# A change to a kernel

A Trainium2 kernel in raw Bass. Each change is traced through the code before it is run; then its result is given, and at the end why.

## The inputs

From the reference program:

~~~python
kernel_name = 'mk_audio_tower_d1_tok_audfeat768_r4_b19ad9'
~~~

The reference program's inputs, by name, type and shape:

~~~text
x: float32 [32, 125, 192]
L0_tok_w: float32 [192, 1]
L0_tok_b: float32 [1]
L0_attn_w_qkv: float32 [576, 192]
L0_attn_b_qkv: float32 [576]
L0_attn_w_proj: float32 [192, 192]
L0_attn_b_proj: float32 [192]
L0_attn_sw_qkv: float32 [576]
L0_attn_sw_proj: float32 [192]
L0_attn_s_a1: float32 [1]
L0_attn_s_attn: float32 [1]
L0_attn_s_a2: float32 [1]
L0_attn_s_a3: float32 [1]
L0_ffn_scale: float32 [192]
L0_ffn_gate_w: float32 [16, 192]
L0_ffn_gate_b: float32 [16]
L0_ffn_w1: float32 [16, 192, 384]
L0_ffn_b1: float32 [16, 384]
L0_ffn_w2: float32 [16, 192, 192]
L0_ffn_b2: float32 [16, 192]
~~~

## The kernel

This version passes the check below. Parts that the changes do not touch are left out, as marked.

~~~python
from contextlib import ExitStack
import numpy as np
import concourse.bass as bass
from concourse import mybir
ALU = mybir.AluOpType
ACT = mybir.ActivationFunctionType
AX = mybir.AxisListType.X
F32 = mybir.dt.float32
F16 = mybir.dt.float16
BF16 = mybir.dt.bfloat16
I8 = mybir.dt.int8
I16 = mybir.dt.int16
I32 = mybir.dt.int32
U16 = mybir.dt.uint16
B, N, C = 32, 125, 192
KEEP = 88
H, DH = 12, 16
E, FF = 16, 192
T = B * KEEP
TT = T // 128
NQ = B // 4
NT = 3 * NQ
MAIN = 96
TAIL = 32
HC = 3
CA, CB = 128, C - 128
XS = 16.0
WS = 64.0
# ... lines 29 to 34 left out
def audio_tower(nc, x, tok_w, tok_b, w_qkv, b_qkv, w_proj, b_proj, sw_qkv, sw_proj, s_a1, s_attn,
                s_a2, s_a3, ffn_scale, gate_w, gate_b, w1, b1, w2, b2, out):
    ctx = ExitStack()
    with ctx:
# ... lines 39 to 45 left out
        base_dram = nc.dram_tensor("base_rows", (T, C), F32, kind="Internal").ap()
        arena = sb("arena", [128, B * C], F32)
# ... lines 48 to 69 left out
        xsel = sb("xsel", [128, NT, C], F32)
        w1s = sb("w1s", [128, 4, E, 2 * FF], F16)
        w2s = sb("w2s", [128, 4, E, C], F16)
        tT = sb("tT", [128, 3, T], F16)
        tE = sb("tE", [128, T], F16)
# ... lines 75 to 84 left out
        S_ratio = sb("S_ratio", [128, H, KEEP], U16)
        S_rb = sb("S_rb", [128, H, KEEP], BF16)
        S_p = sb("S_p", [128, H, KEEP], I16)
# ... lines 88 to 95 left out
        WA = sb("WA", [128, 768 + C], F16)
        WD = sb("WD", [128, 768 + C], F16)
# ... lines 98 to 100 left out
        idh = sb("idh", [128, 128], F16)
# ... lines 102 to 112 left out
        one_row = sb("one_row", [128, 1], F32)
# ... lines 114 to 124 left out
        mv = sb("mv", [128, NT, 2], F32)
        mv2 = sb("mv2", [128, NT, 2], F32)
        rs = sb("rs", [128, 6, NT], F32)
        b2s = sb("b2s", [MAIN, C], F16)
        stage_in = [stage, tT[:, :, :].rearrange("p a b -> p (a b)").bitcast(F32)[:, 0:3072].rearrange("p (e x) -> p e x", e=2)]
        w_nat = tE[0:MAIN, :].bitcast(F32)[:, 0:6 * C].rearrange("p (j c) -> p j c", j=6)
# ... lines 131 to 133 left out
        w_wide = pTs[0:MAIN, :, :].rearrange("p a b -> p (a b)").bitcast(F16).rearrange("p (j c) -> p j c", j=6)
# ... lines 135 to 145 left out
        aw = [carve([2, 2 * FF], F16, 2) for _ in range(2)]
        aT = [carve([2, 384], F16, 2) for _ in range(2)]
# ... lines 148 to 152 left out
        tw = pTs[:, :, :].rearrange("p a b -> p (a b)")[:, 0:3 * 2 * C].bitcast(F16).rearrange("p (i c) -> p i c", i=3)
        used[0] = 0
        based = [carve([3, C], F32, 4) for _ in range(2)]
        flat = stage[:, :, :].rearrange("p a b -> p (a b)")
        offs = [0]
        def cut(width):
            offs[0] += TT * width
            return flat[:, offs[0] - TT * width:offs[0]].rearrange("p (t w) -> p t w", t=TT)
# ... lines 161 to 164 left out
        fwide = S_sq[:, :, :].rearrange("p a b -> p (a b)")[:, 0:TT * 48].bitcast(F16).rearrange("p (t r) -> p t r", t=TT)
        extra = sb("extra", [128, 3 * E + C], F32)
        stb = sb("stb", [128, NT, 6], F32)
        pS = pb("pS", [128, 4, 512], F32)
        pP = pb("pP", [128, 2, 1024], BF16)
        pO = pb("pO", [128, 512], F32)
        pX = pb("pX", [128, 512], F32)
        proj_ps = pP[:, 1, 512:896].bitcast(F32)
        s_all = pS[:, :, 0:HC * KEEP]
        u_all = S_u[:, :, :].rearrange("p (j c) m -> p j (c m)", j=4)
        xsel_ps = [pS[:, 2 * i:2 * i + 2, :].rearrange("p b (t c) -> p (b t) c", t=2)[:, 0:3, 0:C] for i in range(2)]
        bc_ps = [pO[:, 0:4 * N].rearrange("p (b n) -> p b n", b=4), pX[:, 0:4 * N].rearrange("p (b n) -> p b n", b=4)]
        wT_ps = [pP[:, i, :].bitcast(F16) for i in range(2)]
        wpT_ps = pS[:, 3, :].bitcast(BF16)[:, 0:HC * C].rearrange("p (c n) -> p c n", c=HC)
        xT_ps = pX[:, 0:C].bitcast(F16).rearrange("p (k n) -> p k n", k=3)
        v_ps = pX[0:MAIN, 0:2 * C].rearrange("p (b c) -> p b c", b=2)
        first_ps = [pX] + [pS[:, j, :] for j in range(4)] + [pO]
# ... lines 182 to 188 stand in the diff
        names = """tok_loaded small_loaded pads_zeroed nat_loaded nat8 nat_wide zeroed wt_ps wt_done consts
            iota_ready masks_ready
            scored score_ready diag_ready bcast tied ranked picked gathered evac_x stat_a stat_b var1 root1 rstd1
            norm1 high1 low1 pool_steps xT_tail xr_filled xr_drained qk_cast v_8 v_cast
# ... lines 193 to 199 stand in the diff
            h_ready g_done l_done gs_ready a_ready hi_ready lo_ready aT_filled aTs_ready mm2_done
            res_ready""".split()
        s = {n: sem(n) for n in names}
        x_loaded = [sem(f"x_loaded{i}") for i in range(4)]
        stage_loaded = [sem(f"stage_loaded{i}") for i in range(2)]
        base_loaded = [sem(f"base_loaded{i}") for i in range(2)]
        out_stored = [sem(f"out_stored{i}") for i in range(2)]
        base_saved = [sem(f"base_saved{i}") for i in range(2)]
# ... lines 208 to 213 left out
        def tile_slots(eng, slot):
# ... lines 215 to 219 left out
            for st in range(15, NT + 3):
                slot(st, st, st // 3)
        def pair_slots(eng, slot):
            for st in range(16):
                slot(st, st, 0)
            with eng.Fori(1, TT // 2) as i:
                for st in range(16):
                    slot(st + 16, i * 16 + st, i)
            for st in range(16, 19):
                slot(st + 16 * (TT // 2 - 1), 8 * TT + st - 16, TT // 2)
        block = ctx.enter_context(nc.Block())
        @block.sync
        def _(sp):
            def small(dst, src):
                sp.dma_start(dst, src, allow_slow_non_contiguous=True).then_inc(s["small_loaded"], 16)
            sp.dma_start(wtok[:, :], tok_w.rearrange("c o -> o c").partition_broadcast(N) if False else
                         tok_w.rearrange("c o -> (o c)").partition_broadcast(N)).then_inc(s["tok_loaded"], 16)
            for g in range(4):
                sp.dma_start(x_in[:, 8 * g:8 * g + 8, :],
# ... lines 239 to 241 left out
            sp.dma_start(w_nat, w_qkv.rearrange("(j p) c -> p j c", p=MAIN)).then_inc(s["nat_loaded"], 16)
            sp.dma_start(wp_nat, w_proj.rearrange("(j p) c -> p j c", p=MAIN)).then_inc(s["nat_loaded"], 16)
# ... lines 244 to 250 left out
            sp.wait_ge(s["pads_zeroed"], 2)
# ... lines 252 to 255 left out
            sp.wait_ge(s["extra_zero"], 1)
            gT = gate_w.rearrange("e c -> c e")
            for dst, src in ((extra[:, 0:E], gT[0:CA]), (extra[0:CB, E:2 * E], gT[CA:C]),
                             (extra[64:64 + CB, E:2 * E], gT[CA:C]),
# ... lines 260 to 263 left out
                sp.dma_start(dst, src, allow_slow_non_contiguous=True).then_inc(s["extra_loaded"], 16)
            def load_pair(r, e):
                st, two = stage_in[r], bass.ds(e, 2)
                loads = [(st[:, :, 0:384], w1[two, 0:CA, :]), (st[:, :, 768:960], w2[two, 0:CA, :])]
                for p in (0, 64):
                    loads += [(st[p:p + CB, :, 384:768], w1[two, CA:C, :]), (st[p:p + CB, :, 960:1152], w2[two, CA:C, :])]
                for dst, src in loads:
                    sp.dma_start(dst, src.rearrange("e k f -> k e f")).then_inc(stage_loaded[r], 16)
                for p in (64, 96):
                    sp.dma_start(st[p:p + 1, :, 1152:1536], b1[two, :].unsqueeze(0)).then_inc(stage_loaded[r], 16)
            sp.wait_ge(s["zeroed"], 7)
            for r in range(2):
                load_pair(r, 2 * r)
            with sp.Fori(1, E // 4) as i:
                for r in range(2):
                    sp.wait_ge(s["stage_low"], i * 20 + 10 * (r - 1))
                    load_pair(r, i * 4 + 2 * r)
            for q in range(NQ):
                r = q % 2
                sp.wait_ge(s["base_ready"], 3 * (q + 1))
                row = 4 * KEEP * q
                sp.dma_start(base_dram[row:row + 3 * KEEP].rearrange("(i p) c -> p i c", p=KEEP),
                             based[r][0:KEEP, :, :]).then_inc(base_saved[r], 16)
                row += 3 * KEEP
                sp.dma_start(base_dram[row:row + 64].rearrange("(i p) c -> p i c", p=TAIL),
# ... lines 289 to 296 stand in the diff
                sp.dma_start(base_in[r], base_dram[bass.ts(t, 128), :]).then_inc(base_loaded[r], 16)
            def store(r, t, count):
                sp.wait_ge(s["res_ready"], count)
                sp.dma_start(out_rows[bass.ts(t, 128), :], res[r]).then_inc(out_stored[r], 16)
            for r in range(2):
                sp.sem_inc(out_stored[r], 16)
                load_base(r, r)
            with sp.Fori(0, TT // 2 - 1) as i:
# ... lines 305 to 307 left out
            for r in range(2):
                store(r, TT - 2 + r, TT - 1 + r)
            for r in range(2):
                sp.wait_ge(out_stored[r], 16 * TT // 2 + 16)
        @block.gpsimd
        def _(pool):
# ... lines 314 to 316 left out
            for t in (idf, idh, idb):
# ... lines 318 to 321 left out
            for t in (idf, idh, idb):
# ... lines 323 to 328 left out
            for t in (WA, WD, stage[:, :, 1152:1536], stage_in[1][:, :, 1152:1536], vq[0], vq[1], wp_wide):
                pool.memset(t[tuple([slice(None)] * len(t.shape))], 0.0).then_inc(s["zeroed"], 1)
            def low_extra():
                pool.wait_ge(s["extra_high"], 4)
                for done, (dst, a, b) in enumerate(((gws[:, 1, :], extra[:, 0:E], gws[:, 0, :]),
                                                    (gws[0:CB, 3, :], extra[0:CB, E:2 * E], gws[0:CB, 2, :]),
# ... lines 335 to 338 left out
            def low_expert(m, e, r, half):
                st, done = stage_in[r][:, half, :], m * 10 + 5 * half
                pool.wait_ge(s["stage_high"], m * 3 + 3)
                for k_, (rows, kind, ws, at, width) in enumerate(((slice(0, 128), 0, w1s, 0, 384), (slice(0, CB), 2, w1s, 384, 384),
                                                                  (slice(96, 128), 3, w1s, 1152, 384), (slice(0, 128), 0, w2s, 768, C),
                                                                  (slice(0, CB), 2, w2s, 960, C))):
# ... lines 345 to 359 left out
            for g in range(NQ + 3):
                if g < NQ:
# ... lines 362 to 393 left out
            def slot(st, n, q):
                i, rn = st % 3, (st // 3 + 1) % 2
                if 2 <= st <= NT + 1:
# ... lines 397 to 401 left out
                if st == 22:
                    pool.wait_ge(s["nat8"], 8)
                    pool.wait_ge(s["oq_ready"], n - 1)
                    pool.memset(tE[64:128, :], 0.0).then_inc(s["te_ones"], 1)
                    for m, p in enumerate((64, 96)):
                        pool.wait_ge(s["te_ones"], m + 1)
                        pool.memset(tE[p:p + 1, :], XS).then_inc(s["te_ones"], 1)
                    pool.wait_ge(s["te_ones"], 3)
                if i == 0 and st < NT:
                    for half in range(2):
                        low_expert(q, q * 2 + half, st // 3 % 2, half)
                if st // 3 + 1 < NQ:
# ... lines 414 to 418 left out
                if i == 2 and st // 3 + 2 < NQ:
                    low_x(q + 2)
            tile_slots(pool, slot)
            for q in range(NQ):
                pool.wait_ge(s["scaled2"], q + 1)
                pool.wait_ge(s["high2"], q + 1)
                low_halves(pool, tw, ts_, s["low2"])
            pool.wait_ge(s["te_ones"], 3)
            pool.wait_ge(s["fw_high"], 2)
            pool.tensor_tensor(fwide[:, :, 32:32 + E], fw2[:, :, :], fwide[:, :, 0:E],
                               ALU.subtract).then_inc(s["fw_low"], 1)
        @block.scalar
        def _(act):
            act.wait_ge(s["zeroed"], 7)
            act.wait_ge(s["nat8"], 8)
            act.activation(w_wide[:, :, 0:C], w_i8, ACT.Copy).then_inc(s["nat_wide"], 1)
            act.activation(w_wide[:, :, C:256], w_i8[:, :, CA:C], ACT.Copy).then_inc(s["nat_wide"], 1)
            for j in range(2):
                act.activation(wp_wide[:, j, :, 0:DH], wp_i8[:, j, :].rearrange("p (h d) -> p h d", d=DH),
                               ACT.Copy).then_inc(s["nat_wide"], 1)
            act.wait_ge(s["wt_ps"], 3)
            for dst, src in ((WA, wT_ps[0]), (WD, wT_ps[1])):
                act.activation(dst[:, 0:768].rearrange("p (g d) -> p g d", d=32)[:, :, 0:DH],
                               src[:, 0:2 * C].rearrange("p (g d) -> p g d", d=DH), ACT.Copy).then_inc(s["wt_done"], 1)
                act.activation(dst[:, 768:768 + C], src[:, 2 * C:3 * C], ACT.Copy).then_inc(s["wt_done"], 1)
            act.activation(WpT[:, :, :], wpT_ps, ACT.Copy).then_inc(s["wt_done"], 1)
            def high_extra():
                act.wait_ge(s["extra_scaled"], 1)
                for dst, src in ((gws[:, 0, :], extra[:, 0:E]), (gws[:, 2, :], extra[:, E:2 * E]),
                                 (gws[64:128, 3, :], extra[64:128, 2 * E:3 * E]), (b2s[:, :], extra[0:MAIN, 3 * E:])):
                    act.activation(dst, src, ACT.Copy).then_inc(s["extra_high"], 1)
            def high_bias(m, e, r):
                act.wait_ge(s["bias_scaled"], m + 1)
                act.activation(w1s[64:128, 3, bass.ds(e, 2), :], stage_in[r][64:128, :, 1152:1536],
                               ACT.Copy).then_inc(s["stage_high"], 1)
                act.wait_ge(s["stage_scaled"], m + 1)
                act.activation(w2s[:, 0:4:2, bass.ds(e, 2), :].rearrange("p k e f -> p e k f"),
                               stage_in[r][:, :, 768:1152].rearrange("p e (k f) -> p e k f", k=2),
                               ACT.Copy).then_inc(s["stage_high"], 1)
            def high_w1(e, r):
                act.activation(w1s[:, 0:4:2, bass.ds(e, 2), :].rearrange("p k e f -> p e k f"),
                               stage_in[r][:, :, 0:768].rearrange("p e (k f) -> p e k f", k=2),
                               ACT.Copy).then_inc(s["stage_high"], 1)
            for q in range(NQ):
                act.wait_ge(s["gathered"], q + 1)
# ... lines 464 to 481 stand in the diff
                act.wait_ge(s["norm1"], 3 * q + 3)
                act.activation(xw[:, :, 0:C], xn[:, :, :], ACT.Copy).then_inc(s["high1"], 1)
            def quant_qk(q, c, bank=pX):
                act.wait_ge(s["xr_filled"], 11 * q + (4 + c))
                if c == 0:
                    act.wait_ge(s["qk_cast"], 6 * q)
                act.activation(qk8[:, c, :], bank[:, 0:384], ACT.Identity, scale=qkA[:, c:c + 1],
                               bias=qkB[:, c:c + 1]).then_inc(s["xr_drained"], 1)
            def quant_scores(n):
                act.wait_ge(s["scores_ready"], n + 1)
                act.activation(u_all, s_all, ACT.Identity, scale=k(K_UQ)).then_inc(s["u_ready"], 1)
            act.wait_ge(s["consts"], 1)
            high_x(0)
            for c in range(6):
                quant_qk(0, c, first_ps[c])
            high_x(1)
            quant_scores(0)
            def slot(st, n, q):
                i, nxt = st % 3, st // 3 + 1 < NQ
                if st < NT:
                    act.wait_ge(s["w_ready"], n + 1)
                    act.wait_ge(s["pow_ready"], n)
# ... lines 504 to 529 stand in the diff
                        act.wait_ge(s["o_ready"], n - 1)
                    act.activation(pTs[0:KEEP, 0:8, :].rearrange("p h n -> p (h n)"), pP[0:KEEP, 0, :],
                                   ACT.Copy).then_inc(s["pTs_ready"], 1)
                    act.wait_ge(s["pT_ready"], 2 * n)
# ... lines 534 to 550 stand in the diff
            tile_slots(act, slot)
            act.wait_ge(s["var2"], 1)
# ... lines 553 to 563 stand in the diff
            act.wait_ge(s["fw_zero"], 1)
            for col in (0, 64):
                act.activation(fwide[:, :, col:col + E], fw2[:, :, :], ACT.Copy).then_inc(s["fw_high"], 1)
            for g in range(3):
                act.wait_ge(s["fwT_filled"], g + 1)
                m = min(8, TT - 8 * g)
                act.activation(fwT[:, 1024 * g:1024 * g + 128 * m], fwT_psum[g][:, 0:128 * m],
                               ACT.Copy).then_inc(s["fwT_ready"], 1)
            def pair(st, p, it):
                r = st % 2
                if 1 <= st <= 8 * TT:
# ... lines 575 to 577 left out
                    act.activation(aw[1 - r][:, :, 0:FF], act_f, ACT.Copy).then_inc(s["hi_ready"], 1)
                if st < 8 * TT:
# ... lines 580 to 583 left out
                if 2 <= st <= 8 * TT + 1:
# ... lines 585 to 587 left out
                    act.activation(aT[r], aT_ps[r], ACT.Copy).then_inc(s["aTs_ready"], 1)
            pair_slots(act, pair)
        @block.vector
        def _(dve):
            chain = [0]
            def link(ins):
                chain[0] += 1
                ins.then_inc(s["dve_chain"], 1)
                dve.wait_ge(s["dve_chain"], chain[0])
            dve.wait_ge(s["tok_loaded"], 16)
            for b in range(B):
# ... lines 599 to 602 left out
                dve.tensor_tensor_reduce(junk[b % 10], x_in[:, b, :], wtok[:, :], 1.0, 0.0, ALU.mult, ALU.add,
# ... lines 604 to 606 left out
            dve.tensor_scalar(scoreb[:, :], score[:, :], sc[0:N, 0:1], None, ALU.add).then_inc(s["score_ready"], 1)
# ... lines 608 to 614 left out
            def constants():
# ... lines 616 to 626 left out
                link(dve.tensor_tensor(k(K_X), kf[:, 13:14], kf[:, 16:17], ALU.add))
                link(dve.reciprocal(k(K_IX), k(K_X)))
                link(dve.tensor_scalar(k(K_GB), k(K_IX), -0.5, 0.5, ALU.mult, ALU.add))
# ... lines 630 to 638 left out
                link(dve.memset(one_row[:, :], 0.0))
                for p in (64, 96):
                    link(dve.memset(one_row[p:p + 1, :], 1.0))
                link(dve.tensor_scalar(one_ws[:, :], one_row[:, :], WS, None, ALU.mult))
# ... lines 643 to 649 left out
                dve.tensor_scalar(extra[:, :], extra[:, :], WS, None, ALU.mult).then_inc(s["extra_scaled"], 1)
                dve.memset(kf[:, 20:21], 0.0).then_inc(s["consts"], 1)
            def stats_x(q):
                dve.wait_ge(s["evac_x"], q + 1)
                for i in range(3):
# ... lines 655 to 657 left out
                    dve.bn_stats(st6[:, i, :], xsel[:, n, :]).then_inc(s["stat_a"], 1)
# ... lines 659 to 663 left out
            for g in range(NQ):
# ... lines 665 to 671 left out
                for j in range(4):
                    b = 4 * g + j
                    dve.wait_ge(s["tied"], b + 1)
                    dve.scalar_tensor_tensor(junk[5 + b % 5][:, 0:N], bc_ps[g % 2][0:N, j, :], scoreb[:, b:b + 1],
                                             junk[b % 5][:, 0:N], ALU.is_gt, ALU.add,
# ... lines 677 to 681 left out
            for q in range(NQ - 4, NQ):
                stats_x(q)
            dve.wait_ge(s["stat_b"], NT)
            dve.tensor_scalar(rs[:, 0, :], mv[:, :, 1], LN_EPS, None, ALU.add).then_inc(s["var1"], 1)
            dve.wait_ge(s["root1"], 1)
            link(dve.reciprocal(rs[:, 2, :], rs[:, 1, :]))
            link(dve.tensor_scalar(rs[:, 3, :], rs[:, 2, :], XS, None, ALU.mult))
            def norm_x(q):
                for i in range(3):
                    if i == 0:
                        dve.wait_ge(s["low1"], 2 * q)
                    dve.tensor_scalar(xn[:, i, :], xsel[:, 3 * q + i, :], mv[:, 3 * q + i, 0:1],
                                      rs[:, 3, bass.ds(3 * q + i, 1)], ALU.subtract, ALU.mult).then_inc(s["norm1"], 1)
# ... lines 695 to 703 left out
            def quant_v(q, h, first):
# ... lines 705 to 707 left out
                dve.tensor_tensor(v8[0:MAIN, 2 * h:2 * h + 2, :], vacc[0:MAIN],
                                  vB[0:MAIN, :].unsqueeze(1).broadcast_to([MAIN, 2, C]), ALU.add).then_inc(s["v_8"], 1)
            dve.wait_ge(s["gathered"], NQ)
# ... lines 711 to 717 left out
            def slot(st, n, q):
                i, nxt = st % 3, st // 3 + 1 < NQ
                m = n - 3
                if st < NT:
# ... lines 722 to 727 left out
                    dve.scalar_tensor_tensor(S_w[:, :, :], S_u[:, :, :], k(K_C),
                                             negmx[:, :].unsqueeze(2).broadcast_to([128, H, KEEP]), ALU.add,
                                             ALU.add).then_inc(s["w_ready"], 1)
                if st >= 3:
                    dve.wait_ge(s["proj_ready"], n - 2)
# ... lines 733 to 738 stand in the diff
                    dve.wait_ge(s["y_ready"], n)
                    dve.wait_ge(s["sum1_ready"], n)
                    if st >= 2:
                        dve.wait_ge(s["rb_ready"], n - 1)
                    dve.tensor_tensor(S_ratio[:, :, :], S_sq[:, :, :], esum1[:, :].unsqueeze(2).broadcast_to([128, H, KEEP]),
# ... lines 744 to 753 left out
                if nxt and i == 0:
                    evac_xT(q + 1, 1)
                if st >= 3:
                    dve.wait_ge(s["pr_a"], n - 2)
                    dve.tensor_tensor(pr8[:, :], pr[:, :], pB[:, :], ALU.add).then_inc(s["pr_b"], 1)
                if st < NT:
                    dve.wait_ge(s["g_ready"], n + 1)
                    dve.wait_ge(s["sq_ready"], n)
                    dve.scalar_tensor_tensor(S_rho[:, :, :], S_g[:, :, :], k(K_X), S_w[:, :, :], ALU.mult,
                                             ALU.subtract).then_inc(s["rho_ready"], 1)
                    dve.wait_ge(s["e_ready"], n)
# ... lines 765 to 778 stand in the diff
                if st >= 3:
                    dve.wait_ge(s["pr_b"], n - 2)
                    dve.scalar_tensor_tensor(xsel[:, m, :], pr8[:, :], sc[:, 4:5], xsel[:, m, :], ALU.mult,
                                             ALU.add).then_inc(s["resid"], 1)
                if nxt and i == 2:
                    quant_v(q + 1, 1, False)
                if i == 2 and st // 3 + 2 < NQ:
                    norm_x(q + 2)
                if st >= 3:
                    dve.wait_ge(s["resid"], n - 2)
                    dve.bn_stats(stb[:, m, :], xsel[:, m, :]).then_inc(s["stats2"], 1)
                if st < NT:
# ... lines 791 to 794 left out
                    dve.scalar_tensor_tensor(S_e[:, :, :], S_sq[:, :, :], k(K_KK), S_pow[:, :, :].bitcast(BF16), ALU.add,
# ... lines 796 to 798 left out
                    dve.tensor_reduce(esum[:, :], S_e[:, :, :], AX, ALU.add).then_inc(s["sum_ready"], 1)
# ... lines 800 to 803 left out
            dve.wait_ge(s["stats2"], NT)
            for n in range(NT):
                ins = dve.bn_aggr(mv2[:, n, :], stb[:, n, :])
            link(ins)
            mean, var = mv2[:, :, 0], mv2[:, :, 1]
            dve.tensor_scalar(rs[:, 0, :], var, LN_EPS, None, ALU.add).then_inc(s["var2"], 1)
            dve.wait_ge(s["root2"], 1)
            link(dve.reciprocal(rs[:, 2, :], rs[:, 1, :]))
            link(dve.tensor_tensor(rs[:, 3, :], var, rs[:, 2, :], ALU.mult))
            link(dve.tensor_tensor(rs[:, 3, :], rs[:, 3, :], rs[:, 2, :], ALU.mult))
            dve.tensor_scalar(rs[:, 3, :], rs[:, 3, :], LN_EPS, None, ALU.add).then_inc(s["ssq2"], 1)
            dve.wait_ge(s["root2"], 2)
# ... lines 816 to 822 stand in the diff
                    n = 3 * q + i
                    dve.wait_ge(s["tT_filled"], n + 1)
                    at = 4 * KEEP * q + KEEP * i
                    dve.tensor_copy(tT[:, :, at:at + KEEP], tT_ps[n % 2][:, :, 0:KEEP]).then_inc(s["tT_drained"], 1)
                    at = 4 * KEEP * q + 3 * KEEP + TAIL * i
# ... lines 828 to 840 stand in the diff
                    n = 3 * q + i
                    dve.tensor_scalar(tn[:, i, :], xsel[:, n, :], mv2[:, n, 0:1], rs[:, 5, n:n + 1], ALU.subtract,
                                      ALU.mult).then_inc(s["norm2"], 1)
                dve.wait_ge(s["norm2"], 3 * q + 3)
                if q:
                    dve.wait_ge(s["low2"], 2 * q)
                    dve.wait_ge(s["high2"], q)
                dve.tensor_tensor(ts_[:, :, :], tn[:, :, :], fsc[:, :].unsqueeze(1).broadcast_to([128, 3, C]),
                                  ALU.mult).then_inc(s["scaled2"], 1)
                if q:
                    evac_tT(q - 1)
            evac_tT(NQ - 1)
            dve.wait_ge(s["scaled2"], NQ)
            dve.wait_ge(s["norm2"], NT)
            dve.wait_ge(s["stage_low"], 5 * E)
            dve.memset(fwide[:, :, :], 0.0).then_inc(s["fw_zero"], 1)
            link(dve.memset(gates[:, :, E:], NEG))
            dve.wait_ge(s["gate_filled"], 1)
            dve.tensor_scalar(gates[:, :, 0:E], gate_psum, 1.0 / (XS * WS), None, ALU.mult).then_inc(s["gates_ready"], 1)
            dve.wait_ge(s["gates_ready"], 1)
            for t in range(TT):
                ins = dve.max(best[:, t, :], gates[:, t, 0:E])
            ins.then_inc(s["best_ready"], 1)
# ... lines 864 to 867 left out
            for t in range(TT):
                ins = dve.match_replace(out=marked[:, t, :], in_to_replace=keep4[:, t, :], in_values=gates[:, t, :],
                                        imm_value=POS)
            ins.then_inc(s["marked_ready"], 1)
            dve.tensor_tensor(fw[:, :, :], gates[:, :, 0:E], best[:, :, 0:1].broadcast_to([128, TT, E]),
# ... lines 873 to 877 left out
            link(dve.tensor_reduce(fsum[:, :], fw[:, :, :], AX, ALU.add))
            link(dve.reciprocal(frec[:, :], fsum[:, :]))
            link(dve.tensor_tensor(fwq[:, :, :], fw[:, :, :], frec[:, :].unsqueeze(2).broadcast_to([128, TT, E]), ALU.mult))
            dve.tensor_scalar(fw2[:, :, :], fwq[:, :, :], 256.0, None, ALU.mult).then_inc(s["fw_ready"], 1)
            link(dve.tensor_scalar(fwq[:, :, :], fwq[:, :, :], 0.25, None, ALU.mult))
            def finish_tile(tpar, t, iters):
# ... lines 884 to 886 left out
                dve.scalar_tensor_tensor(res[tpar], sum_ps[tpar], 2.0 ** -14, base_in[tpar], ALU.mult,
                                         ALU.add).then_inc(s["res_ready"], 1)
            def pair(st, p, it):
                r = st % 2
                if 1 <= st <= 8 * TT:
# ... lines 892 to 901 left out
                if st < 8 * TT:
                    dve.wait_ge(s["h_ready"], p + 1)
                    dve.wait_ge(s["gs_ready"], p)
                    dve.tensor_scalar(glu, hid_ps[r][:, :, 0:FF], 1.0 / (XS * WS), 7.0, ALU.mult,
                                      ALU.min).then_inc(s["g_done"], 1)
                if 1 <= st <= 8 * TT:
# ... lines 908 to 910 left out
                if st < 8 * TT:
                    if st >= 2:
                        dve.wait_ge(s["a_ready"], 2 * p - 2)
                    dve.tensor_scalar(lin[r], hid_ps[r][:, :, FF:2 * FF], -6.0 * XS * WS, 8.0 * XS * WS, ALU.max,
                                      ALU.min).then_inc(s["l_done"], 1)
                if st == 12:
                    finish_tile(0, 0, 0)
                elif st % 16 == 4 and 16 < st < 8 * TT:
# ... lines 919 to 925 stand in the diff
        def _(pe):
            pe.wait_ge(s["masks_ready"], 5)
            def gather(g):
                pe.wait_ge(s["picked"], 4 * g + 4)
                if g >= 2:
                    pe.wait_ge(s["evac_x"], g - 1)
                for i in range(3):
                    pe.matmul(xsel_ps[g % 2][0:MAIN, i, :], pick[g % 2][:, i, :], x_in[:, 4 * g + i, :],
                              start=True, stop=True)
                    ins = pe.matmul(xsel_ps[g % 2][MAIN:128, i, :], pick[g % 2][:, 3, TAIL * i:TAIL * i + TAIL],
                                    x_in[:, 4 * g + 3, :], start=True, stop=True)
                ins.then_inc(s["gathered"], 1)
            for g in range(NQ):
# ... lines 939 to 941 left out
                pe.matmul((pO, pX)[g % 2][:, 0:4 * N],
                          ones[0:N, :], diag[g % 4].rearrange("p b n -> p (b n)"),
                          start=True, stop=True).then_inc(s["bcast"], 1)
                if g == 1:
                    pe.wait_ge(s["nat_wide"], 4)
                    for kind in range(2):
                        for j in range(6):
                            ins = pe.transpose(wT_ps[kind][:, MAIN * j:MAIN * j + MAIN],
                                               w_wide[:, j, 128 * kind:128 * kind + 128], idh[0:MAIN, 0:MAIN])
                        ins.then_inc(s["wt_ps"], 1)
                    for c in range(HC):
                        for j in range(2):
                            ins = pe.transpose(wpT_ps[:, c, MAIN * j:MAIN * j + MAIN],
                                               wp_wide[:, j, 4 * c:4 * c + 4, :].rearrange("p h d -> p (h d)"), idb[0:MAIN, 0:MAIN])
                    ins.then_inc(s["wt_ps"], 1)
# ... lines 957 to 960 left out
            for g in range(NQ - 3, NQ):
                gather(g)
            pe.wait_ge(s["evac_x"], NQ)
            pe.wait_ge(s["ranked"], B)
            def transpose_x(q, i):
                pe.wait_ge(s["xr_drained"], 11 * q + i)
                src = xw[:, i, :]
                pe.transpose(xT_ps[:, 0, :], src[:, 0:CA], idh[:, :])
                pe.transpose(xT_ps[:, 1, :], src[:, 256:384], idh[:, :])
                pe.transpose(xT_ps[:, 2, :], src[:, CA:CA + 128], idh[:, :]).then_inc(s["xr_filled"], 1)
            def project_qk(q, c, bank=pX):
                pe.wait_ge(s["xr_drained"], 11 * q + (3 + c) if bank is pX else 3)
                pe.wait_ge(s["xT_tail"], 3 * q + 3)
                for kind, W in enumerate((WA, WA, WD)):
                    ins = pe.matmul(bank[:, 0:384], W[:, 128 * c:128 * c + 128], xT[:, kind, :],
                                    start=kind == 0, stop=kind == 2)
                ins.then_inc(s["xr_filled"], 1)
            def project_v(q, h, bank=v_ps):
                pe.wait_ge(s["xr_drained"], 11 * q + (9 + h) if bank is v_ps else 9)
                for b in range(2):
                    i = 2 * h + b
                    for kind, W in enumerate((WA, WA, WD)):
                        ins = pe.matmul(bank[:, b, :], xT[:, kind, MAIN * i:MAIN * i + MAIN], W[:, 768:768 + C], start=kind == 0, stop=kind == 2)
                ins.then_inc(s["xr_filled"], 1)
            def scores(n, Q, i, r):
                pe.wait_ge(s["qk_cast"], 6 * Q + 6)
                pe.wait_ge(s["u_ready"], n)
                for c in range(HC):
                    for rows, at, m, b in ((slice(0, MAIN), MAIN * i, MAIN, i),
                                           (slice(MAIN, 128), 3 * MAIN + TAIL * i, TAIL, 3)):
                        for j in range(4):
                            blk = slice(32 * j, 32 * j + 32)
                            ins = pe.matmul(pS[rows, j, KEEP * c:KEEP * c + KEEP], qT[r][blk, c, at:at + m],
                                            kT[r][blk, c, MAIN * b:MAIN * b + KEEP], start=True, stop=True)
                ins.then_inc(s["scores_ready"], 1)
# ... lines 996 to 998 left out
            for c in range(6):
                project_qk(0, c, first_ps[c])
            pe.wait_ge(s["xr_drained"], 9)
            project_v(0, 0, v_first[0])
            project_v(0, 1, v_first[1])
            pe.wait_ge(s["xr_drained"], 11)
            scores(0, 0, 0, 0)
# ... lines 1006 to 1012 stand in the diff
                    Q = q if (st + 1) % 3 else q + 1
                    scores(n + 1, Q, (st + 1) % 3, ((st + 1) // 3) % 2)
                if nxt and i == 0:
                    pe.wait_ge(s["low1"], 2 * (q + 1) + 2)
# ... lines 1017 to 1024 stand in the diff
                        pe.wait_ge(s["pTs_ready"], 2 * n - 2)
                    for h in range(8):
                        ins = pe.transpose(pP[0:KEEP, 0, 128 * h:128 * h + 128], S_p[:, h, :].bitcast(BF16), idb[:, :])
                    ins.then_inc(s["pT_ready"], 1)
                    if st >= 3:
                        pe.wait_ge(s["pr_a"], n - 2)
                    for h in range(8, 12):
                        ins = pe.transpose(pP[0:KEEP, 1, 128 * (h - 8):128 * (h - 8) + 128], S_p[:, h, :].bitcast(BF16),
                                           idb[:, :])
                    ins.then_inc(s["pT_ready"], 1)
# ... lines 1035 to 1041 stand in the diff
                    pe.wait_ge(s["oq_ready"], n - 1)
                    if st >= 3:
                        pe.wait_ge(s["pr_a"], n - 2)
                    pe.wait_ge(s["pTs_ready"], 2 * n if st <= NT else 2 * NT)
                    for c in range(HC):
                        ins = pe.matmul(proj_ps, oq[:, 128 * c:128 * c + 128], WpT[:, c, :],
                                        start=c == 0, stop=c == HC - 1)
                    ins.then_inc(s["proj_ready"], 1)
                if 1 <= st <= NT:
# ... lines 1051 to 1055 left out
                        pe.wait_ge(s["o8_ready"], n - 1)
                    for c in range(HC):
                        for j in range(4):
                            for b, lo, hi in ((ip, 0, MAIN), (3, MAIN, 128)):
                                ins = pe.matmul(pO[32 * j:32 * j + 32, 128 * c + lo:128 * c + hi],
# ... lines 1061 to 1069 stand in the diff
            for q in range(NQ):
                pe.wait_ge(s["low2"], 2 * q + 2)
                for i in range(3):
                    n = 3 * q + i
                    if n >= 2:
                        pe.wait_ge(s["tT_drained"], 2 * (n - 1))
                    src, dst = tw[:, i, :], tT_ps[n % 2]
# ... lines 1077 to 1083 stand in the diff
            for t in range(TT):
                cols = slice(128 * t, 128 * t + 128)
                for n, (lhs, kind) in enumerate(((tT[:, 0, cols], 0), (tT[:, 0, cols], 1), (tT[:, 1, cols], 0),
# ... lines 1087 to 1098 stand in the diff
                if st < 8 * TT:
                    t = it * 2 + (st % 16) // 8
                    if st >= 2:
                        pe.wait_ge(s["l_done"], p - 1)
                        pe.wait_ge(s["g_done"], p - 1)
                    for e in range(2):
                        ee = 2 * (st % 8) + e
                        for n, (lhs, kind) in enumerate(((tT[:, 0, bass.ts(t, 128)], 0), (tT[:, 0, bass.ts(t, 128)], 1),
                                                         (tT[:, 1, bass.ts(t, 128)], 0), (tT[:, 2, bass.ts(t, 128)], 2),
# ... lines 1108 to 1113 stand in the diff
                    if st >= 4:
                        pe.wait_ge(s["aTs_ready"], p - 3)
                    for e in range(2):
                        src = aw[r][:, e, :]
                        dst = aT_ps[r][:, e, :].rearrange("p (k n) -> p k n", k=3)
                        pe.transpose(dst[:, 0, :], src[:, 0:CA], idh[:, :])
                        pe.transpose(dst[:, 1, :], src[:, 256:384], idh[:, :])
                        ins = pe.transpose(dst[:, 2, :], src[:, CA:CA + 128], idh[:, :])
                    ins.then_inc(s["aT_filled"], 1)
                if st >= 3:
# ... lines 1124 to 1130 left out
                    for e in range(2):
# ... lines 1132 to 1134 left out
                        for n, (lhs, kind, rows) in enumerate(((0, 0, 128), (0, 1, 128), (1, 0, 128), (2, 2, 128),
                                                               (2, 3, CB))):
                            ins = pe.matmul(sum_ps[tpar], src[0:rows, lhs, :], w2s[0:rows, kind, ee, :], start=False,
                                            stop=last and n == 4)
                    ins.then_inc(s["mm2_done"], 1)
# ... lines 1140 to 1143 left out
_OUTS = [((B, KEEP, C), 'float32')]
# ... lines 1145 to 1162 left out
~~~

## The check

Each version is built for the chip and then run in the instruction-level simulator with its race detector on. The run must end, and the outputs must be finite and agree with the reference within bounds. A version can fail by a data race, a semaphore race, a deadlock, NaN or inf, wrong values, a read of memory that it has not written, or a refusal by the build. The simulator fills memory that was never written with NaN and refuses most reads of bytes that still belong to an earlier tile. The race detector takes semaphore waits and drains, with what follows from them, as order. Queue order serves between TensorE's matmuls and transposes, except in the row-tile case below; on another engine it does not order a compute instruction's write after an earlier compute instruction's read, whatever the distance. It also counts as data races, when nothing orders them, two engines on one PSUM bank and 32-partition quadrant, reads included; two matmuls from different row tiles of one tiling mode into one bank and quadrant; and two Pool instructions in which different Q7 cores both read or both write the same 16 partitions, the cores being counted from each operand's start partition. A wait on an engine's compute instruction covers its earlier compute instructions. Most reads of SBUF or PSUM bytes last written under another tensor's name are refused, padding included.

## Change 1, to the kernel above

~~~diff
--- before.py
+++ after.py
@@ -182,7 +182,7 @@
         v_first = [bank[0:MAIN, 0:2 * C].rearrange("p (b c) -> p b c", b=2) for bank in (pX, pS[:, 0, :])]
         tT_ps = [b[:, 0:C].bitcast(F16).rearrange("p (k n) -> p k n", k=3) for b in (pX, pO)]
         gate_psum = pP[:, 0, :].bitcast(F32)[:, 0:TT * E].rearrange("p (t e) -> p t e", t=TT)
-        fwT_psum = [pS[:, i, :].bitcast(F16)[0:MAIN, :] for i in range(3)]
+        fwT_psum = [b[0:MAIN, :].bitcast(F16) for b in (pX, pO, pX)]
         hid_ps = [pS[:, 0:2, 0:2 * FF], pS[:, 2:4, 0:2 * FF]]
         aT_ps = [b[:, 0:384].bitcast(F16).rearrange("p (e n) -> p e n", e=2) for b in (pX, pO)]
         sum_ps = [pP[:, i, :].bitcast(F32)[:, 0:C] for i in range(2)]
@@ -193,7 +193,7 @@
             scores_ready u_ready max_ready w_ready g_ready rho_ready pow_ready sq_ready e_ready
             sum_ready sum1_ready ln_ready y_ready ratio_ready rb_ready p_ready pT_ready pTs_ready o_ready
             o8_ready oq_ready proj_ready pr_a pr_b resid stats2
-            dve_chain root2 var2 ssq2 base_ready base_saved norm2 scaled2 high2 low2 tT_filled tT_drained te_copied
+            dve_chain root2 var2 ssq2 base_ready base_saved norm2 scaled2 high2 low2 tT_filled tT_drained te_copied coeffs
             te_ones stage_scaled bias_scaled stage_high stage_low extra_loaded extra_scaled extra_high extra_low extra_zero
             gate_filled gates_ready best_ready keep_ready marked_ready gsub gexp fw_ready fw_zero fw_high fw_low
             fwT_filled fwT_ready
@@ -289,8 +289,6 @@
                              based[r][MAIN:128, 0:2, :]).then_inc(base_saved[r], 16)
                 sp.dma_start(base_dram[row + 64:row + KEEP],
                              based[r][MAIN:MAIN + KEEP - 64, 2, :]).then_inc(base_saved[r], 16)
-            sp.wait_ge(s["tT_drained"], 2 * NT)
-            sp.dma_start(tE[0:CB, :], tT[0:CB, 2, :]).then_inc(s["te_copied"], 16)
             for r in range(2):
                 sp.wait_ge(base_saved[r], 48 * NQ // 2)
             def load_base(r, t):
@@ -464,18 +462,17 @@
                 act.activation(xsel[:, 3 * q:3 * q + 3, :], xsel_ps[q % 2], ACT.Copy).then_inc(s["evac_x"], 1)
                 if q == 0:
                     high_extra()
-                if q in (1, 4):
-                    m = q // 3
-                    st = stage_in[m]
+                if q == 1:
+                    st = stage_in[0]
                     act.wait_ge(s["consts"], 1)
-                    act.wait_ge(stage_loaded[m], 128)
+                    act.wait_ge(stage_loaded[0], 128)
                     act.activation(st[64:128, :, 1152:1344], st[64:128, :, 1152:1344], ACT.Copy, scale=WS)
                     act.activation(st[64:128, :, 1344:1536], st[64:128, :, 1344:1536], ACT.Identity, scale=WS,
                                    bias=one_ws[64:128, :]).then_inc(s["bias_scaled"], 1)
                     act.activation(st[:, :, 0:1152], st[:, :, 0:1152], ACT.Copy, scale=WS).then_inc(s["stage_scaled"], 1)
-                if q in (2, 5):
-                    high_bias(q // 3, 2 * (q // 3), q // 3)
-                    high_w1(2 * (q // 3), q // 3)
+                if q == 2:
+                    high_bias(0, 0, 0)
+                    high_w1(0, 0)
             act.wait_ge(s["var1"], 1)
             act.activation(rs[:, 1, :], rs[:, 0, :], ACT.Sqrt).then_inc(s["root1"], 1)
             def high_x(q):
@@ -504,26 +501,27 @@
                     act.activation(S_g[:, :, :], S_w[:, :, :], ACT.Identity, scale=k(K_IX),
                                    bias=k(K_GB)).then_inc(s["g_ready"], 1)
                 if nxt and i == 1:
-                    quant_qk(q + 1, 0)
+                    quant_qk(q + 1, 1)
                 if st < NT - 1:
                     quant_scores(n + 1)
-                if nxt and i == 1:
-                    quant_qk(q + 1, 1)
                 if 2 <= st <= NT + 1:
                     act.wait_ge(s["o_ready"], n - 1)
                     if st >= 3:
                         act.wait_ge(s["oq_ready"], n - 2)
                     act.activation(o8[:, :], pO[:, 0:384], ACT.Identity, scale=k(K_CO)).then_inc(s["o8_ready"], 1)
-                late, r = i == 0 and 3 <= st <= 18, (st // 3 + 1) % 2
-                if late:
-                    high_bias(q + 1, q * 2 + 2, r)
+                if nxt and i == 1:
+                    quant_qk(q + 1, 2)
+                if i == 2 and st <= 20:
+                    high_bias(q + 1, q * 2 + 2, (st // 3 + 1) % 2)
+                if i == 0 and 3 <= st < NT:
+                    high_w1(q * 2, st // 3 % 2)
                 if st < NT:
                     act.wait_ge(s["rho_ready"], n + 1)
                     if st >= 1:
                         act.wait_ge(s["ratio_ready"], n)
                     act.activation(S_sq[:, :, :], S_rho[:, :, :], ACT.Square, bias=k(K_NB2)).then_inc(s["sq_ready"], 1)
                 if nxt and i == 1:
-                    quant_qk(q + 1, 2)
+                    quant_qk(q + 1, 3)
                 if 1 <= st <= NT:
                     act.wait_ge(s["pT_ready"], 2 * n - 1)
                     if st >= 2:
@@ -534,17 +532,14 @@
                     act.activation(pTs[0:KEEP, 8:12, :].rearrange("p h n -> p (h n)"), pP[0:KEEP, 1, 0:512],
                                    ACT.Copy).then_inc(s["pTs_ready"], 1)
                 if nxt and i == 1:
-                    quant_qk(q + 1, 3)
                     quant_qk(q + 1, 4)
                 if i == 2 and st // 3 + 2 < NQ:
                     high_x(q + 2)
-                if late:
-                    high_w1(q * 2 + 2, r)
                 if st < NT:
                     act.wait_ge(s["e_ready"], n + 1)
                     act.activation(S_sq[:, :, :], S_e[:, :, :], ACT.Ln, bias=k(K_TINY)).then_inc(s["ln_ready"], 1)
-                if nxt and i == 1:
-                    quant_qk(q + 1, 5)
+                if nxt and i < 2:
+                    quant_qk(q + 1, 5 * i)
                 if st < NT:
                     act.wait_ge(s["ln_ready"], n + 1)
                     act.activation(S_sq[:, :, :], S_sq[:, :, :], ACT.Exp, scale=-1.0).then_inc(s["y_ready"], 1)
@@ -553,11 +548,30 @@
             act.activation(rs[:, 1, :], rs[:, 0, :], ACT.Sqrt).then_inc(s["root2"], 1)
             act.wait_ge(s["ssq2"], 1)
             act.activation(rs[:, 4, :], rs[:, 3, :], ACT.Sqrt).then_inc(s["root2"], 1)
+            def base_rows(q):
+                r = q % 2
+                act.wait_ge(s["coeffs"], 1)
+                if q >= 2:
+                    act.wait_ge(base_saved[r], 48 * (q // 2))
+                for i in range(3):
+                    n = 3 * q + i
+                    act.activation(based[r][:, i, :], xsel[:, n, :], ACT.Identity, scale=rs[:, 1, n:n + 1],
+                                   bias=rs[:, 0, n:n + 1]).then_inc(s["base_ready"], 1)
+            def last_rows(q):
+                act.wait_ge(s["tT_drained"], 6 * q + 6)
+                act.activation(tE[0:CB, 4 * KEEP * q:4 * KEEP * (q + 1)], tT[0:CB, 2, 4 * KEEP * q:4 * KEEP * (q + 1)],
+                               ACT.Copy).then_inc(s["te_copied"], 1)
             for q in range(NQ):
                 act.wait_ge(s["scaled2"], q + 1)
                 if q:
                     act.wait_ge(s["tT_filled"], 3 * q)
                 act.activation(tw[:, :, 0:C], ts_[:, :, :], ACT.Copy).then_inc(s["high2"], 1)
+                if q >= 2:
+                    base_rows(q - 2)
+                    last_rows(q - 2)
+            for q in range(NQ - 2, NQ):
+                base_rows(q)
+                last_rows(q)
             act.wait_ge(s["gsub"], 1)
             act.activation(fw2[:, :, :], fw[:, :, :], ACT.Exp).then_inc(s["gexp"], 1)
             act.wait_ge(s["fw_ready"], 1)
@@ -733,6 +747,14 @@
                     dve.tensor_tensor(pr[:, :], proj_ps, pA[:, :], ALU.mult).then_inc(s["pr_a"], 1)
                 if nxt and i == 0:
                     evac_xT(q + 1, 0)
+                if i == 1 and st <= 19:
+                    r = (st // 3 + 1) % 2
+                    stg = stage_in[r]
+                    dve.wait_ge(stage_loaded[r], q * 64 + 64 * (3 - r))
+                    dve.tensor_scalar(stg[64:128, :, 1152:1344], stg[64:128, :, 1152:1344], WS, None, ALU.mult)
+                    dve.tensor_scalar(stg[64:128, :, 1344:1536], stg[64:128, :, 1344:1536], one_row[64:128, :], WS,
+                                      ALU.add, ALU.mult).then_inc(s["bias_scaled"], 1)
+                    dve.tensor_scalar(stg[:, :, 0:1152], stg[:, :, 0:1152], WS, None, ALU.mult).then_inc(s["stage_scaled"], 1)
                 if nxt and i == 2:
                     scale_v(q + 1, 0)
                 if 1 <= st <= NT:
@@ -765,14 +787,6 @@
                     dve.tensor_scalar(S_pow[:, :, :], S_g[:, :, :], 127.0, 128.0, ALU.add, ALU.mult).then_inc(s["pow_ready"], 1)
                 if nxt and i == 0:
                     evac_xT(q + 1, 2)
-                if i == 0 and 3 <= st <= 18:
-                    r = (st // 3 + 1) % 2
-                    stg = stage_in[r]
-                    dve.wait_ge(stage_loaded[r], q * 64 + 64 * (3 - r))
-                    dve.tensor_scalar(stg[64:128, :, 1152:1344], stg[64:128, :, 1152:1344], WS, None, ALU.mult)
-                    dve.tensor_scalar(stg[64:128, :, 1344:1536], stg[64:128, :, 1344:1536], one_row[64:128, :], WS,
-                                      ALU.add, ALU.mult).then_inc(s["bias_scaled"], 1)
-                    dve.tensor_scalar(stg[:, :, 0:1152], stg[:, :, 0:1152], WS, None, ALU.mult).then_inc(s["stage_scaled"], 1)
                 if nxt and i == 2:
                     quant_v(q + 1, 0, False)
                     scale_v(q + 1, 1)
@@ -816,7 +830,7 @@
             link(dve.reciprocal(rs[:, 5, :], rs[:, 4, :]))
             link(dve.scalar_tensor_tensor(rs[:, 5, :], rs[:, 5, :], XS, rs[:, 2, :], ALU.mult, ALU.mult))
             link(dve.scalar_tensor_tensor(rs[:, 0, :], mean, -1.0, rs[:, 2, :], ALU.mult, ALU.mult))
-            link(dve.tensor_scalar(rs[:, 1, :], rs[:, 2, :], 1.0, None, ALU.add))
+            dve.tensor_scalar(rs[:, 1, :], rs[:, 2, :], 1.0, None, ALU.add).then_inc(s["coeffs"], 1)
             dve.wait_ge(s["stage_low"], 5 * E)
             def evac_tT(q):
                 for i in range(3):
@@ -828,13 +842,6 @@
                     m = min(TAIL, KEEP - TAIL * i)
                     dve.tensor_copy(tT[:, :, at:at + m], tT_ps[n % 2][:, :, MAIN:MAIN + m]).then_inc(s["tT_drained"], 1)
             for q in range(NQ):
-                r = q % 2
-                if q >= 2:
-                    dve.wait_ge(base_saved[r], 48 * (q // 2))
-                for i in range(3):
-                    n = 3 * q + i
-                    dve.tensor_scalar(based[r][:, i, :], xsel[:, n, :], rs[:, 1, n:n + 1], rs[:, 0, n:n + 1], ALU.mult,
-                                      ALU.add).then_inc(s["base_ready"], 1)
                 if q:
                     dve.wait_ge(s["scaled2"], q)
                 for i in range(3):
@@ -919,7 +926,6 @@
                     finish_tile(1, it * 2 - 1, it - 1)
                 elif st % 16 == 12 and st < 8 * TT:
                     finish_tile(0, it * 2, it)
-            dve.wait_ge(s["fwT_ready"], 3)
             pair_slots(dve, pair)
             finish_tile(1, TT - 1, TT // 2 - 1)
         @block.tensor
@@ -1006,7 +1012,7 @@
             def slot(st, n, q):
                 i, nxt = st % 3, st // 3 + 1 < NQ
                 if nxt and i == 1:
-                    project_qk(q + 1, 0)
+                    project_qk(q + 1, 1)
                 if nxt and i == 2:
                     project_v(q + 1, 0)
                 if st < NT - 1:
@@ -1017,8 +1023,8 @@
                     transpose_x(q + 1, 0)
                     transpose_x(q + 1, 1)
                 if nxt and i == 1:
-                    project_qk(q + 1, 1)
                     project_qk(q + 1, 2)
+                    project_qk(q + 1, 3)
                 if 1 <= st <= NT:
                     pe.wait_ge(s["p_ready"], n)
                     if st >= 2:
@@ -1035,7 +1041,7 @@
                 if nxt and i == 0:
                     transpose_x(q + 1, 2)
                 if nxt and i == 1:
-                    project_qk(q + 1, 3)
+                    project_qk(q + 1, 4)
                 if nxt and i == 2:
                     project_v(q + 1, 1)
                 if 2 <= st <= NT + 1:
@@ -1061,9 +1067,8 @@
                                                 vq[rp][0:KEEP, b, 4 * c + j, :], pTs[0:KEEP, 3 * j + c, lo:hi],
                                                 start=True, stop=True)
                     ins.then_inc(s["o_ready"], 1)
-                if nxt and i == 1:
-                    project_qk(q + 1, 4)
-                    project_qk(q + 1, 5)
+                if nxt and i < 2:
+                    project_qk(q + 1, 5 * i)
             tile_slots(pe, slot)
             pe.wait_ge(s["o8_ready"], NT)
             pe.wait_ge(s["xr_drained"], 11 * NQ)
@@ -1077,7 +1082,7 @@
                     pe.transpose(dst[:, 0, :], src[:, 0:CA], idh[:, :])
                     pe.transpose(dst[:, 1, :], src[:, 256:384], idh[:, :])
                     pe.transpose(dst[:, 2, :], src[:, CA:CA + 128], idh[:, :]).then_inc(s["tT_filled"], 1)
-            pe.wait_ge(s["te_copied"], 16)
+            pe.wait_ge(s["te_copied"], NQ)
             pe.wait_ge(s["te_ones"], 3)
             pe.wait_ge(s["extra_low"], 4)
             pe.wait_ge(s["pr_a"], NT)
@@ -1087,12 +1092,15 @@
                                                  (tT[:, 2, cols], 2), (tE[:, cols], 3))):
                     ins = pe.matmul(gate_psum[:, t, :], lhs, gws[:, kind, :], start=n == 0, stop=n == 4)
             ins.then_inc(s["gate_filled"], 1)
-            pe.wait_ge(s["fw_low"], 1)
-            for t in range(TT):
-                ins = pe.transpose(fwT_psum[t // 8][:, 128 * (t % 8):128 * (t % 8) + 128], fwide[:, t, :], idh[:, :])
-                if t % 8 == 7 or t == TT - 1:
-                    ins.then_inc(s["fwT_filled"], 1)
-            pe.wait_ge(s["fwT_ready"], 3)
+            def transpose_weights():
+                pe.wait_ge(s["fw_low"], 1)
+                for t in range(TT):
+                    if t == 16:
+                        pe.wait_ge(s["fwT_ready"], 1)
+                    ins = pe.transpose(fwT_psum[t // 8][:, 128 * (t % 8):128 * (t % 8) + 128], fwide[:, t, :], idh[:, :])
+                    if t % 8 == 7 or t == TT - 1:
+                        ins.then_inc(s["fwT_filled"], 1)
+                pe.wait_ge(s["fwT_ready"], 3)
             pe.wait_ge(s["stage_low"], 5 * E)
             def pair(st, p, it):
                 r = st % 2
@@ -1108,6 +1116,8 @@
                                                          (tE[:, bass.ts(t, 128)], 3))):
                             ins = pe.matmul(hid_ps[r][:, e, :], lhs, w1s[:, kind, ee, :], start=n == 0, stop=n == 4)
                     ins.then_inc(s["h_ready"], 1)
+                if st == 2:
+                    transpose_weights()
                 if 2 <= st <= 8 * TT + 1:
                     pe.wait_ge(s["hi_ready"], p - 1)
                     pe.wait_ge(s["lo_ready"], 2 * p - 2)
~~~

### Trace

1. Hunks in diff order.
 - `fwT_psum` moves from pS banks 0..2 to pX, pO, pX.
 - Semaphore `coeffs` is added.
 - sp loses the tE DMA and its `tT_drained` wait.
 - ACT's gather phase scales only pair m=0.
 - ACT slots: `quant_qk` is shifted, with c=0 at the end of i==0 and c=5 at the end of i==1. `high_bias` moves to i==2 and `high_w1` to the next i==0.
 - ACT tail: `base_rows` and `last_rows` write `based` and tE[0:64].
 - DVE: stage scaling moves to i==1, st<=19. The last coefficient increments `coeffs`. The based writes and the `fwT_ready` wait are removed.
 - PE: `project_qk` is shifted, the `te_copied` wait becomes NQ, and `transpose_weights` runs inside pair at st==2.
 Constants: NQ=8, NT=24, T=2816, TT=22.

2. fwT banks. Groups t=0..7, 8..15 and 16..21 go to pX, pO and pX. Eight 128-column fp16 transposes fill 2048 bytes, one bank. Before t=16 PE has `pe.wait_ge(s["fwT_ready"], 1)`, so ACT's copy of group 0 is complete before pX is rewritten. ACT's group-1 read of pO overlaps only PE writes in pX. The third group's read ends before `pe.wait_ge(s["fwT_ready"], 3)`, and only then do the aT transposes write pX and pO. Earlier tT_ps readers of both banks are covered by `te_copied` >= 8, since ACT waited `tT_drained` 48. No bank collision is left.

3. Can PE reach `transpose_weights` while ACT is stuck on `fwT_filled`? At st=0 and 1 PE writes hid_ps[0] and hid_ps[1]. At st=2 it waits `l_done` >= 1 and `g_done` >= 1. DVE gives both at st=0, with `gs_ready` >= 0 and no `a_ready` wait because st<2. DVE at st=1 may stop on ACT, but PE no longer needs it. PE then waits `fw_low`, which comes from Pool after `fw_high` from ACT, both ahead of ACT's pair loop. DVE issued `fw_ready` and `fw_zero` before its pairs. The Fori copies use st+16, so st==2 occurs once. The mm2 uses start at st>=3, after the weights are evacuated. No cycle.

4. DVE now writes `glu` and `lin[0]` while the fwide and fw2 reads may still be running. fwide lies in S_sq and flat comes from `stage`. The lines placing `glu` and `lin` are left out, so their overlap cannot be decided; no printed line shows one.

5. Stage scaling on DVE, m=q+1 with q=0..6. The wait is `q*64 + 64*(3-r)`, and each load adds 8*16=128.
 - q=0: r=1 gives 128, the first load of r1.
 - q=1: r=0 gives 256, the second load of r0.
 - q=2: r=1 gives 256.
 - q=6: r=1, m=7 gives 512, the fourth load.
 Load m=2 waits `stage_low` 10, from `low_expert(0)` in Pool slot 0, and DVE needs it in slot 4. Load m=7 needs stage_low 60, which is pair 5 in slot 15, while DVE needs it in slot 19. No cycle is visible.

6. ACT consumption. At st=2, `high_bias(1, 2, 1)` waits scaled counts of 2: ACT's m=0 and DVE's m=1 from slot 1. At st=20 it is m=7 with counts of 8. `high_w1(q*2, ...)` at st=3..21 handles m=1..7 with r=q%2, after the same engine's `stage_scaled` wait for that m. `stage_high` grows bias, w2, w1 per m, so Pool's `m * 3 + 3` still means the whole pair: for m=1 it is 6, reached in ACT slot 3, where Pool asks.
 Can the two producers of `bias_scaled` satisfy the wrong wait? DVE's first increment is in slot 1, after it has consumed ACT slot work such as `u_ready`. That work follows ACT's own m=0 increment and its `high_bias(0,...)` wait in program order. The waits cannot be met by the other increment.

7. qk pipeline. The per-q order on `xr_filled` is still T0,T1,T2,c0..c5,v0,v1 = 11. At st=0 PE ends with `project_qk(1, 0)`, waiting xr_drained 11+3 and `xT_tail` 6. ACT's matching c0 sits between Ln and Exp and waits qk_cast 6, the casts that scores(0) already needed.
 In slot 1, PE c1 waits for c0 drained, done in ACT slot 0. ACT c1 precedes `quant_scores`. PE c2 and c3 follow scores, with ACT c2 after o8. ACT's o8 needs `o_ready` n-1 from PE's previous slot, so PE waiting at c3 is released.

8. c4 and c5. PE c4 follows the pT transposes and waits for c3 drained. ACT c3 is after Square, which needs `rho_ready` n+1 and `ratio_ready` n. DVE reaches those using proj_ready n-2 of the previous PE slot, not PE's c4. ACT then waits `pT_ready`, which PE issued before c4. PE's o matmuls wait pTs, and c5 waits for c4 drained, which ACT does before the e_ready wait. Middle group q=3 is the same with 11*4 = 44 as the base of the `xr_filled` and `xr_drained` counts. For q=7 `nxt` is false on both sides. No deadlock.

9. The producer of `xT_tail` is left out. Three increments per q fit the three `evac_xT` calls, all in DVE's i==0 slot, but that is a reading of the count only. If the tails came from a later Pool slot, c0 at the end of i==0 could block; no printed line says so.

10. `coeffs`. rs[:,0,:] is linked before rs[:,1,:] is written, and `coeffs` rises with the latter, so ACT's wait covers both. The Identity activation takes [128,1] fp32 scale and bias from SBUF, legal for ScalarE by the Trainium skill's page on ScalarE activation LUTs. It computes scale*x+bias, the same formula. xsel's last writes precede stats2, hence coeffs.

11. `based` reuse. For q=2 ACT waits base_saved[0] >= 48, for q=6 >= 144 (q=0,2,4), and for q=7 base_saved[1] >= 144. sp waits base_ready 3(q+1), and only ACT increments it. DRAM rows are read back after 192 on each semaphore, so every save has landed.
 The last two saves have no ACT or PE wait, and `based` is carved after `used[0] = 0`. Whether pair buffers share those bytes is in omitted lines. The old code had no direct base_saved wait there either; its PE waited only on the separate tE DMA. The Trainium skill's DMA page says queue order is not completion order, so that DMA ordered nothing on the chip. How the detector treats it is not shown.

12. tE. `last_rows(q)` waits tT_drained 6q+6, which covers columns 352q..352q+351: mains at 88i, tails at 264+32i with widths 32, 32, 24. Eight calls cover 2816 columns of rows 0:64. Pool's memsets touch rows 64:128 only. PE waits te_copied 8 and te_ones 3 before reading. Loop order: at ACT q=7, last_rows(5) needs 36, which DVE evacuated in its iteration 6, before scaled2 = 8. At the end, last_rows(7) needs 48, from evac_tT(7), fed by PE after Pool's low2 16. Pool needs high2 8, issued by ACT before that wait. Closed.

13. Forecast. The counts, banks and cross-engine waits close on the printed lines. The riskiest new access is the third weight group's rewrite of pX inside the expert pipeline. It is closed by `pe.wait_ge(s["fwT_ready"], 1)` before t=16, and by the `fwT_ready` 3 wait before aT. The residual risk is a race through hidden aliases of `glu`, `lin` or `based`. A pass is expected.

Verdict before the run: it passes the check (chance of passing: 77 in 100).

### Result

The version failed with a data race.

~~~text
RaceCondition: Single-core race (core 0)
WRITE(arena) without proper synchronization with prior op READ(arena) that updates base_saved0 to 160, but this WRITE only waited on base_saved0 >= 144. The prior op is SDMA packets on HWDGE queue of SP (qSPDynamicHW) engines 0,1,2,3,4,5,6,7,8,9,10 (#117 on engine 0).
Prior Instruction I-204 :  SP DMACopy wait:S[base_ready]>=21 out=[dt.float32@base_rows_set+405504:[[192, 88], [16896, 3], [1, 192]]] in=[dt.float32@arena_set:[[6144, 88], [192, 3], [1, 192]]] queue=qSPDynamicHW mode=Copy oob_is_err=True cce_op=AluOpType.bypass single_packet=False ant_dge_precooked=True  update:S[base_saved0]+=16
Current Instruction I-4164 : DVE TensorScalarPtr wait:S[gs_ready]>=0 out=[dt.float32@arena_set:[[6144, 128], [1, 384]]] in=[dt.float32@pS_set:[[2048, 128], [512, 2], [1, 192]], 0.0009765625, 7] op0=AluOpType.mult reverse0=False op1=AluOpType.min reverse1=False apply_transpose=False is_tensor_scalar_addr=False is_scalar_tensor_tensor=False is_tensor_tensor_scan=False negate_second_output=False  update:S[g_done]++1
~~~

## Trying a fix

Step 11 left this alias open. The prior op waits `base_ready` >= 21, so it is q=6's first save out of `based[0]`; it lifts `base_saved0` from 144 to 160. The current op is DVE's first `glu` write, with `gs_ready` >= 0, on the same `arena` bytes. DVE's order reaches only 144, from ACT's `base_rows(6)` wait. Before the change, sp issued the tE DMA after all saves. Its 64 partitions used all 16 rings, whose writes follow earlier reads there, so PE's `te_copied` >= 16 ordered those reads. Removing that DMA set the race off. The repair needs both `base_saved` semaphores at 3*4*16 = 192. Waiting on PE beside `te_copied` passes this through `gate_filled` to every later user and covers `based[1]` too.

~~~diff
--- before.py
+++ after.py
@@ -1084,4 +1084,6 @@
                     pe.transpose(dst[:, 2, :], src[:, CA:CA + 128], idh[:, :]).then_inc(s["tT_filled"], 1)
             pe.wait_ge(s["te_copied"], NQ)
+            for r in range(2):
+                pe.wait_ge(base_saved[r], 48 * NQ // 2)
             pe.wait_ge(s["te_ones"], 3)
             pe.wait_ge(s["extra_low"], 4)
~~~

PE's waits count all saves from both buffers, and DVE waits `gate_filled` before its pairs, so the `glu` write follows them. ACT issues every `base_rows` call before the last `last_rows`, and sp's saves need only `base_ready`, so no cycle forms. The count 192 equals sp's own wait. The residual risk is a second hidden alias, such as one exposed by the removed `fwT_ready` wait on DVE or by the moved `based` writes. A pass is expected. Chance of passing: 82 in 100.

The patched version passed the check.

The pass bears out the cause; the patched version was not run on a chip. It cures the fault: the pair loop's first `glu` write now comes after all the saves from both buffers. It gives up the overlap of those saves with the gate matmuls, which write only pP; a wait just before the DVE pair loop would leave that overlap. ACT's copy and the moved hunks stay, and no run tested any of them alone.

## Why change 1 failed

A read by an SP DMA ends, for a later compute writer, only when its full completion count has been waited for, or when a wait covers a later write on each ring that read from the partitions written; the second is what the removed tE DMA gave. ACT's copy into tE carries neither. On a chip nothing orders the pair either: an overwrite before the read would store wrong base rows; how often that happens was not run.

The trace in hindsight. Step 11 reached the place: "The last two saves have no ACT or PE wait". It then set the matter aside with "that DMA ordered nothing on the chip". That is false. Queue order alone does not show that an earlier DMA's writes have landed, but within one ring a later packet's write comes after an earlier packet's read. The tE DMA wrote on each ring that the saves used, and PE waited for its full count.

The same step checked `base_saved` only for reuse by q=2, q=6 and q=7 and for sp's read-back. It never followed the full count to the engines that write in the pair loop. The printed `used[0] = 0` before `based = [carve(...)]`, after `aw` and `aT` were carved, already announced two generations of buffers on one store. With the last link to the saves deleted, that called for a race forecast.

Step 13 listed the alias as residual risk yet forecast a pass. Steps 2, 3 and 5 to 8 recount correctly.

To carry over. When a change replaces a DMA by an engine copy, list which earlier DMAs on that queue had their reads covered by its semaphore wait, ring by ring. Then check that every later writer of their source bytes, under any carved alias, is still ordered after those DMAs' full counts, or after a later write on each ring that read from the partitions it writes (a later DMA of that queue that moves each shared byte on the same ring needs neither).
